# A change to a kernel

A Trainium2 kernel in raw Bass. Each change is traced through the code before it is run; then its result is given, and at the end why.

## The inputs

From the reference program:

~~~python
kernel_name = 'mk_sandwich_d2_jaxref_r8_893c63'
~~~

The reference program's inputs, by name, type and shape:

~~~text
L0_attn_x: float32 [4, 512, 256]
L0_attn_A_log: float32 [256, 16]
L0_attn_D: float32 [256]
L0_attn_W_xproj: float32 [96, 256]
L0_attn_W_dt: float32 [256, 64]
L0_attn_b_dt: float32 [256]
L0_ffn_gamma: float32 [256]
L0_ffn_beta: float32 [256]
L0_ffn_weight: float32 [256, 256]
L0_ffn_bias: float32 [256]
L0_ffn_alpha: float32 [256]
L1_attn_W_delta: float32 [256, 128]
L1_attn_W_dt: float32 [128, 256]
L1_attn_b_dt: float32 [256]
L1_attn_W_B: float32 [256, 16]
L1_attn_W_C: float32 [256, 16]
L1_attn_A_log: float32 [256, 16]
L1_attn_D: float32 [256]
L1_ffn_gate_w: float32 [16, 256]
L1_ffn_w1: float32 [16, 176, 256]
L1_ffn_w2: float32 [16, 256, 176]
L1_ffn_w3: float32 [16, 176, 256]
L1_ffn_sw1: float32 [352, 256]
L1_ffn_sw2: float32 [256, 352]
L1_ffn_sw3: float32 [352, 256]
~~~

## The kernel

This version passes the check below. Parts that the changes do not touch are left out, as marked.

~~~python
import concourse.bass as bass
from concourse import mybir
from contextlib import ExitStack
F32 = mybir.dt.float32
BF16 = mybir.dt.bfloat16
U32 = mybir.dt.uint32
ALU = mybir.AluOpType
ACT = mybir.ActivationFunctionType
AX = mybir.AxisListType
P = 128
D = 256
H = D // P
BATCH, SEQ = 4, 512
T = BATCH * SEQ
C = T // P
CQ = 4
Q = C // CQ
N = 16
RANK = (64, 128)
E = 16
ES = 18
INTER = 176
IR = INTER - P
SR = 2 * INTER - 2 * P
EPS = 1e-5
# ... lines 26 to 32 stand in the diff
SHARED_FIRST = 14
ZERO_TILES = 2
SHARED_CHUNKS, ROW_STORES = 4, 11
UNROLLED = LOADS + 10
def sandwich_kernel(nc, x, eye, a_log, d_skip, w_in, w_dt, b_dt, gamma, beta, weight, bias, alpha,
                    gate_wt, upper, counts, w13, w2, w2s, row_id, c_rows, x_sorted, y_tok, out):
    ctx = ExitStack()
    with ctx:
        def sb(name, shape, dt=F32):
            return ctx.enter_context(nc.sbuf_tensor(name, shape, dt))
        def sem(name):
            return ctx.enter_context(nc.semaphore(name))
        X = sb("residual", [P, C, D])
        tok_a = sb("tok_a", [P, C, D])
        feat_a = sb("feat_a", [P, H, T])
        arena = sb("arena", [P, 3 * H * T // 1])
        dtT = arena[:, 0:H * T].rearrange("p (h t) -> p h t", h=H)
        uT = arena[:, H * T:2 * H * T].rearrange("p (h t) -> p h t", h=H)
        state = arena[:, 2 * H * T:2 * H * T + STATE_RING * H * SEQ].rearrange("p (r t) -> p r t", r=STATE_RING)
        w2a = arena[:, 0:ES * D].rearrange("p (e d) -> p e d", e=ES)
        w2b = arena[:, ES * D:2 * ES * D].rearrange("p (e d) -> p e d", e=ES)
        w2_last = arena[0:SR, (ES + E) * D:(ES + E + 1) * D]
        d_diag = uT[:, 0, 0:H * P].rearrange("p (h d) -> p h d", h=H)
        ring_end = (CREP_RING + 2 * H) * SEQ
        rings = sb("rings", [P, ring_end + 2 * T])
        crep = rings[:, 0:CREP_RING * SEQ].rearrange("p (r t) -> p r t", r=CREP_RING)
        bcT = rings[0:2 * N, ring_end:ring_end + T]
        v_ring = rings[:, ring_end:ring_end + V_RING * CQ * D].rearrange("p (r c d) -> p r c d", r=V_RING, c=CQ)
        dtpT = rings[:, ring_end + T:ring_end + 2 * T]
        bc_rows = [dtpT[RANK[0]:RANK[0] + 2 * N, :], bcT]
        f_moe = rings[:, 0:C * D].rearrange("p (c d) -> p c d", c=C)
        tile_x = rings[:, C * D:C * D + LOADS * D].rearrange("p (r d) -> p r d", r=LOADS)
        tile_y = rings[:, C * D + LOADS * D:C * D + 2 * LOADS * D].rearrange("p (r d) -> p r d", r=LOADS)
        tile_xT = rings[:, C * D + 2 * LOADS * D:C * D + (2 * LOADS + 2) * D]\
            .rearrange("p (r h t) -> p r h t", r=2, h=H)
        w13_sb = sb("w13_sb", [P, H, ES, 2 * INTER])
        ident = sb("ident", [P, P])
# ... lines 70 to 74 left out
        wdt_sb = [sb(f"wdt_sb{l}", [RANK[l], D]) for l in range(2)]
        bdt_sb = [sb(f"bdt_sb{l}", [P, H]) for l in range(2)]
        gamma_sb, beta_sb, bias_sb, alpha_sb = (sb(f"{n}_sb", [P, H]) for n in ("gamma", "beta", "bias", "alpha"))
        fw_sb = sb("fw_sb", [P, H, D])
        fw_sign = sb("fw_sign", [P, H, D], BF16)
        fw_signT = sb("fw_signT", [P, H, D], BF16)
        gatew_sb = sb("gatew_sb", [P, H, E])
# ... lines 82 to 93 stand in the diff
        cut = [0]
        def part(*shape):
            size = 1
            for n in shape:
                size *= n
            view = route[:, cut[0]:cut[0] + size]
            cut[0] += size
            return view.rearrange("p (a b) -> p a b", a=shape[0])
# ... lines 102 to 109 stand in the diff
        inv_at = C * D + 2 * LOADS * D + 2 * D
        inv_p1 = rings[:, inv_at:inv_at + C * P // 2].bitcast(BF16).rearrange("p (c i) -> p c i", c=C)
        inv_p0 = [r.bitcast(BF16).rearrange("p (c i) -> p c i", c=C // 2)
                  for r in (rings[:, inv_at + C * P // 2:inv_at + 3 * C * P // 4],
                            route[:, 3 * C * E + 2 * C * TILES:3 * C * E + 2 * C * TILES + C * P // 4])]
        inv_p = [(inv_p0[0], slice(0, C // 2)), (inv_p0[1], slice(C // 2, C)), (inv_p1, slice(0, C))]
        mix_diag = [rings[:, inv_at + n * P:inv_at + (n + 1) * P] if n < 12 else route[:, (n - 12) * P:(n - 11) * P]
                    for n in range(2 * C)]
        slot_part = sb("slot_part", [P, 2, C], U32)
# ... lines 119 to 129 stand in the diff
        std = sb("std", [P, C])
        rstd, shift = sb("rstd", [P, C]), sb("shift", [P, C])
        std_y, std_r, rstd_y, rstd_r, minus_rstd = (sb(n, [P, C]) for n in ("std_y", "std_r", "rstd_y", "rstd_r", "minus_rstd"))
        scaled_bias = sb("scaled_bias", [P, H])
# ... lines 134 to 139 left out
        top8i = sb("top8i", [P, C, 8], U32)
        top2 = sb("top2", [P, C, 2])
        late = sb("late", [P, 2 * INTER + 4 * INTER + 8 * P])
        silu = late[:, 0:2 * INTER].rearrange("p (k i) -> p k i", k=2)
        gated = late[:, 2 * INTER:6 * INTER].rearrange("p (k i) -> p k i", k=2)
        gatedT = late[:, 6 * INTER:].rearrange("p (k a t) -> p k a t", k=2, a=4)
        abar_pair = [x.rearrange("p (r h t) -> p r h t", r=2, h=H) for x in
                     (rings[:, CREP_RING * SEQ:ring_end], late[:, 0:2 * H * SEQ])]
        early = w13_sb[:, :, :, :].rearrange("p h e i -> p (h e i)")
        a_signT = early[:, C * D:3 * C * D // 2].bitcast(BF16).rearrange("p (h t) -> p h t", h=H)
        w_buf = early[:, 2 * C * D:3 * C * D].rearrange("p (h t) -> p h t", h=H)
        both = [ctx.enter_context(nc.psum_tensor(f"both{i}", [P, H * SEQ], F32)) for i in range(B_RING)]
        bank = [both[i // H][:, i % H * SEQ:(i % H + 1) * SEQ] for i in range(H * B_RING)]
        bank += [ctx.enter_context(nc.psum_tensor(f"bank{i}", [P, 512], F32)) for i in range(H * B_RING, 8)]
        ysum = bank[4:6]
        ysum_of = [bank[4:6], bank[6:8]]
        work = bank[6:8]
        turn_bank = [work, bank[4:6], bank[0:2]]
# ... lines 158 to 165 left out
        dve_done = sem("dve_done")
# ... lines 167 to 196 left out
            sem(n) for n in ("fsign_in", "fsign_out", "fwT_ready", "fwT_copied"))
        ffn_ready = sem("ffn_ready")
        gate_ready, sm_in, sm_out = sem("gate_ready"), sem("sm_in"), sem("sm_out")
        up_ready, silu_ready, gated_ready, gT_ready, gT_copied, moe_ready, moe_copied = (
# ... lines 201 to 206 stand in the diff
        xt_ready, xt_copied, tup_ready, tsilu_ready, tgated_ready, tgT_ready, tgT_copied, ty_ready, ty_copied = (
            sem(n) for n in ("xt_ready", "xt_copied", "tup_ready", "tsilu_ready", "tgated_ready", "tgT_ready",
                             "tgT_copied", "ty_ready", "ty_copied"))
        y_loaded = [[sem(f"y_loaded{k}{q}") for q in range(Q)] for k in range(2)]
# ... lines 211 to 236 left out
        last = first_y + [("x_stat", 0), ("turn", 0), ("y_add", 3), ("turn", 1), ("x_stat", 1), ("gate", 0), ("turn", 2),
                ("x_stat", 2), ("gate", 1), ("pick", 0), ("turn", 3), ("x_stat", 3), ("gate", 2), ("pick", 1),
                ("gate", 3), ("pick", 2), ("x_norm", 0)]
        combine = [("gates", 1), ("gates", 2), ("m_add", 0), ("m_add", 1), ("m_stat", 0), ("m_stat", 1), ("m_norm", 0),
                   ("m_stat", 2), ("m_norm", 1), ("m_stat", 3), ("m_norm", 2), ("m_stat", 4), ("m_norm", 3), ("m_out", 2),
# ... lines 242 to 247 stand in the diff
            return ysum_of[c // CQ % 2][c % CQ // 2][:, c % 2 * D:(c % 2 + 1) * D]
        def norm_of(name):
            return {"y_add": (tok_a, tok_a, y_normed), "f_norm": (tok_a, X, g_normed),
                    "x_norm": (tok_a, X, x_normed), "m_norm": (f_moe, f_moe, m_normed)}[name]
        def f_out(c):
            return f_bank[c // CQ % 2][c % CQ // 2][:, c % 2 * D:(c % 2 + 1) * D]
# ... lines 254 to 258 left out
        def _(sp):
            def load_x(q):
                g = slice(q * CQ, (q + 1) * CQ)
                sp.dma_start(X[:, g, :], x.rearrange("(c p) d -> p c d", p=P)[:, g, :]).then_inc(ld_x[q], 16)
# ... lines 263 to 267 left out
            sp.dma_start(ident[:, :], eye).then_inc(ld_ident, 16)
# ... lines 269 to 281 left out
            sp.dma_start(counts_sb[:, :], counts.partition_broadcast(P)).then_inc(ld_gate, 16)
            sp.dma_start(row_sb[:, :], row_id).then_inc(ld_gate, 16)
            x_tiles = x_sorted.rearrange("(t p) d -> t p d", p=P)
            def store_c(l):
                for q in range(Q):
                    t = slice(q * SEQ, (q + 1) * SEQ)
# ... lines 288 to 305 left out
            for s in range(STEPS):
# ... lines 307 to 309 left out
                if s % 2 == 0:
                    for e in range(s // 2 * ES // (STEPS // 2), (s // 2 + 1) * ES // (STEPS // 2)):
                        sp.dma_start(w13_sb[:, :, e, :], w13[e].rearrange("(h p) i -> p h i", p=P)).then_inc(ld_w13, 16)
            sp.wait_ge(state_free, 2 * STEPS)
            sp.dma_start(w2a[:, E:ES, :], w2s[0:2 * P, :].rearrange("(k p) d -> p k d", p=P)).then_inc(ld_w2, 16)
            sp.dma_start(w2_last, w2s[2 * P:2 * INTER, :]).then_inc(ld_w2, 16)
            sp.dma_start(w2a[:, 0:E, :], w2[:, 0:P, :].rearrange("e p d -> p e d")).then_inc(ld_w2, 16)
            sp.dma_start(w2b[:, 0:E, :], w2[:, P:2 * P, :].rearrange("e p d -> p e d")).then_inc(ld_w2, 16)
            sp.wait_ge(sorted_ready, 16 * 2 * C)
            for i in range(TILES):
                if i >= LOADS:
                    sp.wait_ge(xt_ready, i - LOADS + 1)
                sp.dma_start(tile_x[:, i % LOADS, :], x_sorted[i * P:(i + 1) * P, :]).then_inc(x_loaded[i % LOADS], 16)
            for k in range(LOADS):
                sp.wait_ge(y_stored[k], 16 * len(range(k, TILES, LOADS)))
            for q in range(Q):
                for k in range(2):
                    first = TILES * P + k * T
                    sp.dma_start(y_k[k][:, q * CQ:(q + 1) * CQ, :],
                                 y_tok[first:first + T, :].rearrange("(p c) d -> p c d", p=P)[:, q * CQ:(q + 1) * CQ, :]).then_inc(y_loaded[k][q], 16)
            for c in (*range(0, CQ, 2), *range(2 * CQ, 3 * CQ, 2), *range(CQ, 2 * CQ, 2), *range(3 * CQ, C, 2)):
# ... lines 331 to 334 left out
                sp.dma_start(out.rearrange("(c p) d -> p c d", p=P)[:, c:c + 2, :], X[:, c:c + 2, :]).then_inc(stored, 16)
            sp.wait_ge(stored, 16 * C // 2)
        @block.vector
        def _(dve):
# ... lines 339 to 341 left out
            def done(ins, times=1):
                steps[0] += times
                return ins.then_inc(dve_done, 1)
            def settle():
                dve.wait_ge(dve_done, steps[0])
# ... lines 347 to 396 left out
            def stage(name, q, l):
# ... lines 398 to 410 left out
                elif name == "x_norm" and l < 2:
# ... lines 412 to 420 left out
                    for c in range(q * CQ, (q + 1) * CQ):
                        dve.tensor_scalar(tok_a[:, c, :], X[:, c, :], mom[:, c, 0:1], rstd[:, c:c + 1], ALU.subtract,
                                          ALU.mult).then_inc(norm_ready, 1)
# ... lines 424 to 429 left out
                elif name == "err":
                    if k == 0:
                        ffn_weights()
                    for h in range(H):
                        i = k * H + h + 1
                        dve.wait_ge(exp_ready, i)
                        dve.tensor_scalar(w_buf[:, h, t], uT[:, h, t], 1.0, None, ALU.add).then_inc(w_ready, 1)
                    for h in range(H):
                        i = k * H + h + 1
                        dve.wait_ge(w_ready, i)
                        dve.scalar_tensor_tensor(uT[:, h, t], w_buf[:, h, t], -1.0, uT[:, h, t], ALU.add,
                                                 ALU.subtract).then_inc(err_ready, 1)
# ... lines 442 to 446 left out
                elif name == "dt":
# ... lines 448 to 453 left out
                    for h in range(H):
                        dve.wait_ge(ln_ready, k * H + h + 1)
                        dve.tensor_tensor(dtT[:, h, t], dtT[:, h, t], w_buf[:, h, t], ALU.add).then_inc(dt_ready, 1)
                    for h in range(H - 1):
                        dve.wait_ge(dt_ready, k * H + h + 1)
                        dve.tensor_tensor(uT[:, h, t], dtT[:, h, t], feat_a[:, h, t], ALU.mult).then_inc(u0_ready, 1)
# ... lines 460 to 472 left out
                elif name == "f_norm" and q < 2:
# ... lines 474 to 476 left out
                    for c in range(q * CQ, (q + 1) * CQ):
                        dve.tensor_scalar(tok_a[:, c, :], X[:, c, :], mom[:, c, 0:1], rstd[:, c:c + 1], ALU.subtract,
                                          ALU.mult).then_inc(g_first, 1)
# ... lines 480 to 497 left out
                elif name == "pick":
# ... lines 499 to 520 left out
                    dve.tensor_tensor(picked[:, g, :], onehot[0][:, g, :], onehot[1][:, g, :], ALU.add).then_inc(onehot_ready, 1)
            def ssm_weights(l):
                dve.wait_ge(ld_ssm[l], 32)
                dve.wait_ge(a_exp_ready, l + 1)
                dve.tensor_scalar(a_sb[l][:, :, :], a_sb[l][:, :, :], -1.0, None, ALU.mult).then_inc(a_ready, 1)
# ... lines 526 to 546 left out
            def scan(l):
                settle()
                base = l * STEPS
                dve.wait_ge(edge_ready, len(abar_pair))
                for s in range(STEPS):
# ... lines 552 to 556 left out
                    if s < STEPS - 1:
                        dve.tensor_tensor_scan(h_s, decay_s.rearrange("p h t -> p (h t)"), both[s % B_RING][:, :],
                                               0.0, ALU.mult, ALU.add).then_inc(h_ready, 1)
                    else:
                        dve.tensor_tensor_scan(h_s[:, 0:SEQ], decay_s[:, 0], bank[s % B_RING * H][:, :],
                                               0.0, ALU.mult, ALU.add).then_inc(half_scanned, 1)
                        dve.tensor_tensor_scan(h_s[:, SEQ:H * SEQ], decay_s[:, 1], bank[s % B_RING * H + 1][:, :],
                                               0.0, ALU.mult, ALU.add).then_inc(h_ready, 1)
                    if s == STEPS - 2:
# ... lines 566 to 568 left out
                        else:
                            y_scale(slice(0, 2 * CQ), 2)
# ... lines 571 to 574 left out
            def ffn_weights():
                dve.wait_ge(ld_ident, 16)
                dve.tensor_copy(ident_bf[:, :], ident[:, :]).then_inc(fsign_in, 1)
# ... lines 578 to 580 left out
                settle()
                for h in range(H):
                    done(dve.bn_aggr(mom[:, C - H + h, :], st6[:, C - H + h, :]))
                settle()
                for h in range(H):
                    ins = dve.tensor_scalar(fw_sb[:, h, :], fw_sb[:, h, :], mom[:, C - H + h, 0:1], None, ALU.subtract)
                ins.then_inc(fsign_in, 1)
                dve.wait_ge(fsign_in, 2)
                dve.tensor_tensor(scaled_bias[:, :], bias_sb[:, :], alpha_sb[:, :], ALU.mult).then_inc(bias_ready, 1)
            dve.memset(zeros[:, :], 0.0).then_inc(zeros_ready, 1)
            dve.memset(ones[:, :], 1.0)
# ... lines 592 to 599 left out
            for name, q in last:
                stage(name, q, 2)
            shared_done = [0]
            def shared_gates(n):
                for i in range(shared_done[0], shared_done[0] + n):
# ... lines 605 to 607 left out
                    dve.scalar_tensor_tensor(gated[:, c % 2, g * INTER:(g + 1) * INTER], bank[g][:, INTER:2 * INTER],
                                             x_scale[:, c:c + 1], silu[:, g, :], ALU.mult, ALU.mult).then_inc(gated_ready, 1)
                shared_done[0] += n
            shared_gates(2)
            dve.wait_ge(prefix_ready, 1)
# ... lines 613 to 629 stand in the diff
                                   chunk_end.rearrange("p e c -> p c e"), ALU.add))
            shared_gates(2)
            settle()
            for k in range(2):
                done(dve.tensor_tensor(slot_k, slot, onehot[k], ALU.mult))
                settle()
# ... lines 636 to 647 stand in the diff
            settle()
            done(dve.tensor_copy(slot_tile[:, :, :], slot_part[:, :, :]))
            settle()
            for k in range(2):
                done(dve.scalar_tensor_tensor(slot_row[:, k, :], slot_tile[:, k, :], -float(P), slot_f[:, k, :], ALU.mult, ALU.add))
            settle()
            for k in range(2):
                for part_p, g in inv_p[2 * k:2 * k + 2]:
                    n = g.stop - g.start
                    done(dve.tensor_tensor(part_p, iota_p.unsqueeze(1).to_broadcast([P, n, P]),
                                           slot_row[:, k, g].unsqueeze(2).to_broadcast([P, n, P]), ALU.is_equal))
                shared_gates(2)
                done(dve.tensor_tensor(inv_tile[:, k, :, TILES:], iota_tile.unsqueeze(1).to_broadcast([P, C, TILES]),
                                       slot_tile[:, k, :].unsqueeze(2).to_broadcast([P, C, TILES]), ALU.is_equal))
                settle()
                dve.tensor_tensor(inv_tile[:, k, :, 0:TILES], inv_tile[:, k, :, TILES:],
                                  row_low.unsqueeze(2).to_broadcast([P, C, TILES]), ALU.mult).then_inc(inverse_in, 1)
                dve.wait_ge(inverse_in, 2 * k + 1)
                dve.tensor_scalar(inv_tile[:, k, :, TILES:], inv_tile[:, k, :, TILES:], row_high[:, k:k + 1], None,
                                  ALU.mult).then_inc(inverse_in, 1)
                shared_gates(2)
            def token_rows():
                dve.wait_ge(inverse_ready, 1)
                done(dve.tensor_copy(inv_sb[:, :], work[1][:, 0:TILES]))
                settle()
                done(dve.scalar_tensor_tensor(inv_sb[:, :], work[1][:, TILES:2 * TILES], float(P), inv_sb[:, :], ALU.mult, ALU.add))
# ... lines 674 to 679 stand in the diff
            softmax()
# ... lines 681 to 686 stand in the diff
                                  ALU.mult).then_inc(tgated_ready, 1)
            def tile_out(at, i):
                if i >= LOADS:
                    dve.wait_ge(y_stored[i % LOADS], at.stored(i))
                dve.wait_ge(ty_ready, at(i + 1))
                dve.tensor_copy(tile_y[:, i % LOADS, :], ysum[i % 2][:, 0:D]).then_inc(ty_copied, 1)
            def tile_step(at, i):
                if i >= 0:
# ... lines 695 to 709 stand in the diff
            tile_out(Tile(), TILES - 1)
            for name, q in combine:
                if name == "m_add":
                    dve.wait_ge(moe_copied, (q + 1) * CQ)
                    for k in range(2):
                        dve.wait_ge(y_loaded[k][q], 16)
                        for c in range(q * CQ, (q + 1) * CQ):
                            dve.scalar_tensor_tensor(f_moe[:, c, :], y_k[k][:, c, :], weights[:, c, k:k + 1], f_moe[:, c, :],
                                                           ALU.mult, ALU.add).then_inc(rows_added, 1)
# ... lines 719 to 721 left out
                elif name == "m_stat":
# ... lines 723 to 727 left out
                    settle()
# ... lines 729 to 735 left out
                else:
                    for c in range(mix_part[q].start, mix_part[q].stop, 2):
                        dve.wait_ge(m_normed, c + 2)
                        dve.tensor_tensor(X[:, c:c + 2, :], X[:, c:c + 2, :], f_moe[:, c:c + 2, :], ALU.add).then_inc(out_ready, 1)
        @block.scalar
        def _(act):
# ... lines 742 to 747 left out
            def normalise(name, q, l):
                norms[0] += 1
                act.wait_ge(scale_ready, norms[0])
                g = mix_part[q] if name == "m_norm" else slice(q * CQ, (q + 1) * CQ)
                if name == "y_add" and l == 2:
                    act.activation(minus_rstd[:, g], rstd[:, g], ACT.Copy, scale=-1.0).then_inc(minus_ready, 1)
# ... lines 754 to 759 left out
                for c in range(g.start, g.stop):
                    y = last_y(c) if name == "y_add" and q >= 2 else mix(c) if name == "m_norm" and q >= mixed_first else src[:, c, :]
                    if name == "y_add" and l == 1:
                        ins = act.activation(dst[:, c, :], y, ACT.Copy, scale=rstd_y[:, c:c + 1])
# ... lines 764 to 766 left out
            def row_norm(c):
                act.wait_ge(x_scaled, c // CQ + 1)
                act.activation(tok_a[:, c, :], X[:, c, :], ACT.Copy, scale=x_scale[:, c:c + 1]).then_inc(rows_normed, 1)
            def stage(name, q, l):
                g = slice(q * CQ, (q + 1) * CQ)
                t = slice(q * SEQ, (q + 1) * SEQ)
# ... lines 773 to 786 left out
                elif name == "turn":
                    for h in range(H):
                        act.wait_ge(tr_ready, k * H + h + 1)
                        act.activation(feat_a[:, h, t], turn_bank[l][h][:, :], ACT.Copy).then_inc(tr_copied, 1)
                elif name == "proj":
                    act.wait_ge(proj_ready, 2 * k + 1 - Q if l else k + 1)
                    r = RANK[1] if l else RANK[0] + 2 * N
                    act.activation(dtpT[0:r, t], bank[0][0:r, :], ACT.Copy).then_inc(proj_copied, 1)
                elif name == "bc":
                    act.wait_ge(proj_ready, 2 * k + 2 - Q)
                    act.activation(bcT[:, t], bank[1][0:2 * N, :], ACT.Copy).then_inc(bc_copied, 1)
# ... lines 798 to 822 left out
                elif name == "u_turn":
                    if l == 0 and q == 0:
                        act.wait_ge(fwT_ready, 1)
                        act.activation(fw_signT[:, :, :], bank[1][:, 0:D].bitcast(BF16).rearrange("p (h d) -> p h d", h=H),
                                       ACT.Copy).then_inc(fwT_copied, 1)
# ... lines 828 to 830 left out
                    for j in range(2):
                        act.wait_ge(utr_ready, k * 2 + j + 1)
                        act.activation(tok_a[:, q * CQ + 2 * j:q * CQ + 2 * j + 2, :],
                                       u_bank[l][j][:, :].rearrange("p (c d) -> p c d", c=2), ACT.Copy).then_inc(utr_copied, 1)
# ... lines 835 to 878 left out
            def scan(l):
                act.wait_ge(utr_copied, (l + 1) * Q * 2)
                for s in range(V_RING, STEPS, 2):
                    input_part(l, s)
                    input_part(l, s + 1)
                    if s == PAIR + SUM_LAG + 1:
                        act.wait_ge(state_free, l * STEPS + PAIR)
                        for j in range(2):
                            c = CQ + 2 * j
                            act.activation(tok_a[:, c:c + 2, :], ysum_of[1][j][:, :].rearrange("p (c d) -> p c d", c=2), ACT.Copy)\
# ... lines 889 to 892 left out
            def first_norms(l):
                act.preload_act_table_set("sqrt_and_others")
                for b in range(2):
                    root(slice(b * CQ, (b + 1) * CQ), moments("y", l)[0:2])
# ... lines 897 to 904 left out
            for name, q in last:
                if name not in ("y_stat", "y_add") or q >= 2:
                    stage(name, q, 2)
            def mix_weights(first):
                if first == 2 * CQ * mixed_first:
                    act.wait_ge(weights_ready, 1)
                    act.wait_ge(inverse_ready, 1)
                for n in range(first, min(first + 2, 2 * C)):
                    ins = act.activation(mix_diag[n], ident[:, :], ACT.Copy, scale=weights[:, n // 2, n % 2:n % 2 + 1])
                    if n % (2 * CQ) == 2 * CQ - 1:
                        ins.then_inc(mix_ready, 1)
            def shared(lo, hi):
                for c in range(lo, hi + 2):
                    if c < hi:
                        for g in range(2):
                            act.wait_ge(up_ready, 2 * c + g + 1)
                            act.wait_ge(x_scaled, c // CQ + 1)
                            act.activation(silu[:, g, :], bank[g][:, 0:INTER], ACT.Silu, scale=x_scale[:, c:c + 1])\
                               .then_inc(silu_ready, 1)
                    if lo <= c - 1 < hi:
                        k = (c - 1) % 2
                        act.wait_ge(gT_ready, c)
                        act.activation(gatedT[:, k, 0:2, :], bank[2 + k][:, 0:2 * P].rearrange("p (a b) -> p a b", a=2), ACT.Copy)
                        act.activation(gatedT[0:SR, k, 2, :], bank[2 + k][0:SR, 2 * P:3 * P], ACT.Copy).then_inc(gT_copied, 1)
                        if c == C:
                            act.preload_act_table_set("sqrt_and_others")
                    if c - 2 >= lo:
# ... lines 932 to 936 left out
                        act.activation(f_moe[:, c - 2, :], ysum[c % 2][:, 0:D], ACT.Copy).then_inc(moe_copied, 1)
                        if c == SHARED_FIRST - 1:
                            stage("softmax", 0, 2)
                            act.preload_act_table_set("silu_and_others")
                    if lo == 0:
                        for r in range(CQ + 2 * c, min(CQ + 2 * c + 2, C)):
                            row_norm(r)
# ... lines 944 to 949 stand in the diff
                    act.activation(silu[:, (i + 1) % 2, :], bank[(i + 1) % 2][:, 0:INTER], ACT.Silu).then_inc(tsilu_ready, 1)
# ... lines 951 to 956 stand in the diff
            shared(0, SHARED_FIRST)
            run_tiles(act, tile_step, 0)
            shared(SHARED_FIRST, C)
            for name, q in combine[1:]:
                stage(name, q, 2)
        @block.gpsimd
        def _(pool):
            def product(l):
                for s in range(STEPS):
                    pool.wait_ge(crep_loaded[s % CREP_RING], 16 * (l * STEPS // CREP_RING + s // CREP_RING + 1))
                    if s == STEPS - 1:
                        pool.wait_ge(half_scanned, l + 1)
                        h_first = state[:, s % STATE_RING, 0:SEQ]
                        pool.tensor_tensor(h_first, h_first, crep[:, s % CREP_RING, :], ALU.mult).then_inc(half_ready, 1)
                        pool.wait_ge(h_ready, l * STEPS + s + 1)
                        h_second = state[:, s % STATE_RING, SEQ:H * SEQ]
                        pool.tensor_tensor(h_second, h_second, crep[:, s % CREP_RING, :], ALU.mult).then_inc(hc_ready, 1)
# ... lines 974 to 976 left out
                    c_row = crep[:, s % CREP_RING, :].unsqueeze(1).to_broadcast([P, H, SEQ])
                    pool.tensor_tensor(h_both, h_both, c_row, ALU.mult).then_inc(hc_ready, 1)
            def stage(name, q, l):
                g = slice(q * CQ, (q + 1) * CQ)
                if name == "y_add":
                    if l == 1 and q == 2:
                        pool.wait_ge(g_first, 2 * CQ)
                    for c in range(q * CQ, (q + 1) * CQ):
                        pool.wait_ge(y_normed, (l - 1) * C + c + 1)
                        pool.tensor_tensor(X[:, c, :], X[:, c, :], tok_a[:, c, :], ALU.add).then_inc(y_added, 1)
                elif name == "dt":
                    k = l * Q + q
                    t = slice(q * SEQ, (q + 1) * SEQ)
                    pool.wait_ge(dt_ready, (k + 1) * H)
                    pool.tensor_tensor(uT[:, H - 1, t], dtT[:, H - 1, t], feat_a[:, H - 1, t], ALU.mult).then_inc(u_ready, 1)
# ... lines 992 to 999 left out
            for name, q in last:
                stage(name, q, 2)
            pool.wait_ge(h_ready, 2 * STEPS)
            pool.memset(gatedT[:, :, :, :], 0.0).then_inc(gT_cleared, 1)
            pool.wait_ge(sorted_zeroed, 16 * TILES)
            for k in range(2):
                pool.wait_ge(slots_ready, k + 1)
                for c in range(C):
# ... lines 1008 to 1010 left out
                    pool.indirect_dma_start(out=x_sorted, out_offset=bass.IndirectOffsetOnAxis(ap=slot_u[k][:, c:c + 1], axis=0),
                                            in_=tok_a[:, c, :], in_offset=None).then_inc(sorted_ready, 16)
            pool.wait_ge(rows_ready, 1)
            for i in range(TILES):
                pool.wait_ge(ty_copied, i + 1)
                pool.indirect_dma_start(out=y_tok, out_offset=bass.IndirectOffsetOnAxis(ap=dest[:, i:i + 1], axis=0),
                                        in_=tile_y[:, i % LOADS, :], in_offset=None).then_inc(y_stored[i % LOADS], 16)
            for c in range(0, 2 * CQ, 2):
                pool.wait_ge(m_normed, c + 2)
                pool.tensor_tensor(X[:, c:c + 2, :], X[:, c:c + 2, :], f_moe[:, c:c + 2, :], ALU.add).then_inc(sum_ready, 1)
        @block.tensor
        def _(pe):
# ... lines 1023 to 1147 left out
            def scan(l):
# ... lines 1149 to 1164 left out
                def total(s):
# ... lines 1166 to 1179 left out
                    for h in range(H):
                        if s == STEPS - 1:
                            pe.wait_ge(hc_ready, base + s + 1) if h else pe.wait_ge(half_ready, l + 1)
                        for j in range(CQ):
                            ins = pe.matmul(y_part(b, j, h), state[:, s % STATE_RING, h * SEQ + j * P:h * SEQ + (j + 1) * P],
                                            ident[:, :], start=n == 0 and h == 0 and j % 2 == 0, stop=n == N - 1, is_transpose=True,
# ... lines 1186 to 1201 left out
            def weight_turns():
                pe.wait_ge(fsign_out, 1)
                for i in range(H):
                    for h in range(H):
                        o = bank[1][:, 0:D].bitcast(BF16)[:, i * D + h * P:i * D + (h + 1) * P]
                        ins = pe.transpose(o, fw_sign[:, h, i * P:(i + 1) * P], ident_bf[:, :])
                ins.then_inc(fwT_ready, 1)
            def b_columns(l):
                pe.wait_ge(bc_copied if l else proj_copied, Q)
                lo = 0 if l else RANK[0]
                for c in range(C):
                    ins = pe.transpose(bank[0][:, c * 2 * N:(c + 1) * 2 * N], bc_rows[l][:, c * P:(c + 1) * P],
                                       ident[lo:lo + 2 * N, lo:lo + 2 * N])
# ... lines 1215 to 1223 left out
            for name, q in last:
                stage(name, q, 2)
            def up(xT, e, k):
                for h in range(H):
                    ins = pe.matmul(bank[k][:, 0:2 * INTER], xT[h], w13_sb[:, h, e, :], start=h == 0, stop=h == H - 1)
                return ins
# ... lines 1230 to 1238 stand in the diff
                pe.matmul(work[1][:, 0:C * E], ones[:, :], picked.rearrange("p c e -> p e c"), start=True, stop=True)\
                  .then_inc(prefix_ready, 1)
            def inverse():
                pe.wait_ge(inverse_in, 4)
                for k in range(2):
                    for c in range(C):
                        ins = pe.matmul(work[1][:, 0:2 * TILES], (inv_p1[:, c, :] if k else inv_p0[c // (C // 2)][:, c % (C // 2), :]), inv_tile[:, k, c, :],
                                        start=k == 0 and c == 0, stop=k == 1 and c == C - 1)
                ins.then_inc(inverse_ready, 1)
            def shared(lo, hi):
                for c in range(lo, hi + 2):
                    if c >= hi and lo == 0:
                        tiles_begin(c)
# ... lines 1252 to 1257 stand in the diff
                            if c:
                                pe.wait_ge(gated_ready, 2 * c - 1 + g)
                            up([feat_a[:, h, c * P:(c + 1) * P] for h in range(H)], E + g, g).then_inc(up_ready, 1)
                    if c == 0:
# ... lines 1262 to 1267 left out
                    if lo <= c - 1 < hi:
                        k = (c - 1) % 2
                        pe.wait_ge(gated_ready, 2 * c)
                        for a in range(3):
                            m = P if a < 2 else SR
                            ins = pe.transpose(bank[2 + k][0:m, a * P:(a + 1) * P], gated[:, k, a * P:a * P + m], ident[:, :])
                        ins.then_inc(gT_ready, 1)
                    if c - 2 >= lo:
# ... lines 1276 to 1279 left out
                        o = mix(c - 2) if lo else ysum[k][:, 0:D]
                        pe.matmul(o, gatedT[:, k, 0, :], w2a[:, E, :], start=lo == 0 or c - 2 == lo, stop=False,
                                  skip_group_check=lo > 0)
                        pe.matmul(o, gatedT[:, k, 1, :], w2a[:, E + 1, :], start=False, stop=False, skip_group_check=lo > 0)
                        ins = pe.matmul(o, gatedT[0:SR, k, 2, :], w2_last, start=False, stop=lo == 0, skip_group_check=lo > 0)
                        if lo == 0:
                            ins.then_inc(moe_ready, 1)
            def shared_part(q):
                for c in range(mix_part[q].start, mix_part[q].stop):
                    pe.matmul(mix(c), ident[:, :], f_moe[:, c, :], start=c % 2 == 0, stop=False, skip_group_check=True)
# ... lines 1290 to 1295 left out
                                        skip_group_check=True)
                ins.then_inc(mixed, 1)
            expert_reg = [pe.alloc_register(f"expert{k}") for k in range(LOADS)]
            def expert(i):
# ... lines 1300 to 1311 stand in the diff
                    for h in range(H):
                        if h and i >= 3:
                            pe.wait_ge(ty_copied, at(i - 2))
                        ins = pe.transpose(work[j % 2][:, h * P:(h + 1) * P], tile_x[:, j % LOADS, h * P:(h + 1) * P], ident[:, :])
# ... lines 1316 to 1322 stand in the diff
                if i >= 1:
                    tile_down(at, i - 1)
            def tile_down(at, i):
                if i >= TILES - 3:
                    pe.wait_ge(ty_copied, i - 1)
# ... lines 1328 to 1334 stand in the diff
            shared(0, SHARED_FIRST)
            run_tiles(pe, tile_step, 0)
            shared(SHARED_FIRST, C)
            for q in range(mixed_first, len(mix_part)):
# ... lines 1339 to 1350 left out
class Tile:
    def __init__(self, m=None):
        self.m = m
    def __call__(self, i):
        return i if self.m is None else self.m * LOADS + i
    def loaded(self, i):
        n = 16 * (i // LOADS + 1)
        return n if self.m is None else self.m * 16 + n
    def stored(self, i):
        n = 16 * (i // LOADS)
        return n if self.m is None else self.m * 16 + n
    def slice(self, i):
        return slice(i, i + 1) if self.m is None else bass.ds(self.m * LOADS + i, 1)
def run_tiles(engine, step, begin=-2):
    first = UNROLLED
    rounds = (TILES - 2 - first) // LOADS
    for i in range(begin, first):
        step(Tile(), i)
    with engine.Fori(0, rounds) as m:
        for k in range(LOADS):
            step(Tile(m), first + k)
    for i in range(first + rounds * LOADS, TILES):
        step(Tile(), i)
def kernel(**inputs):
    import numpy as np
# ... lines 1376 to 1378 left out
    i = {k: np.asarray(v) for k, v in inputs.items()}
    sw1, sw3 = (i[f"L1_ffn_{n}"].reshape(ES - E, INTER, D) for n in ("sw1", "sw3"))
    w1, w3 = (np.concatenate([i[f"L1_ffn_{n}"], s]) for n, s in (("w1", sw1), ("w3", sw3)))
    arrays = {
        "x": i["L0_attn_x"].reshape(T, D),
        "eye": np.eye(P, dtype=np.float32),
        "a_log0": i["L0_attn_A_log"], "a_log1": i["L1_attn_A_log"],
        "d_skip0": i["L0_attn_D"].reshape(H, P).T, "d_skip1": i["L1_attn_D"].reshape(H, P).T,
        "w_in0": i["L0_attn_W_xproj"].T,
        "w_in1": np.concatenate([i["L1_attn_W_delta"], i["L1_attn_W_B"], i["L1_attn_W_C"]], axis=1),
        "w_dt0": i["L0_attn_W_dt"].T, "w_dt1": i["L1_attn_W_dt"],
        "b_dt0": i["L0_attn_b_dt"].reshape(H, P).T, "b_dt1": i["L1_attn_b_dt"].reshape(H, P).T,
# ... lines 1391 to 1397 stand in the diff
        "w13": np.concatenate([w1, w3], axis=1).transpose(0, 2, 1), "w2": np.pad(i["L1_ffn_w2"].transpose(0, 2, 1), ((0, 0), (0, 2 * P - INTER), (0, 0))),
        "w2s": i["L1_ffn_sw2"].T,
    }
    arrays = {k: np.ascontiguousarray(v) for k, v in arrays.items()}
# ... lines 1402 to 1405 left out
    ap["out"] = nc.dram_tensor("out", (T, D), F32, kind="ExternalOutput").ap()
    ap["c_rows"] = [nc.dram_tensor(f"c_rows{l}", (N, T), F32, kind="Internal").ap() for l in range(2)]
    ap["x_sorted"] = nc.dram_tensor("x_sorted", (TILES * P, D), F32, kind="Internal").ap()
    ap["y_tok"] = nc.dram_tensor("y_tok", ((TILES + 2 * C) * P, D), F32, kind="Internal").ap()
    sandwich_kernel(nc, **ap)
    r = launch(nc, [arrays], core_ids=[0])
    return r.results[0]["out"].reshape(BATCH, SEQ, D)
~~~

## The check

Each version is built for the chip and then run in the instruction-level simulator with its race detector on. The run must end, and the outputs must be finite and agree with the reference within bounds. A version can fail by a data race, a semaphore race, a deadlock, NaN or inf, wrong values, a read of memory that it has not written, or a refusal by the build. The simulator fills memory that was never written with NaN and refuses most reads of bytes that still belong to an earlier tile.

## Change 1, to the kernel above

~~~diff
--- before.py
+++ after.py
@@ -26,7 +26,10 @@
 STEPS = BATCH * N
 STATE_RING, ABAR_RING, CREP_RING, V_RING, B_RING = 4, 4, 4, 4, 2
 PAIR = 2 * N
-TILES = 2 * T // P + E - 1
+UNIT = P // 2
+UNIT_BITS = 6
+UNITS = 2 * T // UNIT + E - 1
+TILES = (UNITS + 1) // 2
 LOADS = 4
 SUM_LAG = 3
 INVERSE_AT = 11
@@ -82,12 +85,11 @@
         upper_sb = sb("upper_sb", [P, P])
         ones = sb("ones", [P, P])
         zeros = sb("zeros", [P, D])
-        counts_sb = sb("counts_sb", [P, 2 * E + TILES + E * C + P])
+        counts_sb = sb("counts_sb", [P, E + TILES + E * C + P])
         iota_e = counts_sb[:, 0:E]
-        iota_rows = counts_sb[:, E:2 * E]
-        iota_tile = counts_sb[:, 2 * E:2 * E + TILES]
-        not_first = counts_sb[:, 2 * E + TILES:2 * E + TILES + E * C]
-        iota_p = counts_sb[:, 2 * E + TILES + E * C:2 * E + TILES + E * C + P]
+        iota_tile = counts_sb[:, E:E + TILES]
+        not_first = counts_sb[:, E + TILES:E + TILES + E * C]
+        iota_p = counts_sb[:, E + TILES + E * C:E + TILES + E * C + P]
         row_sb = sb("row_sb", [P, 3 + C])
         row_high, row_low = row_sb[:, 1:3], row_sb[:, 3:3 + C]
         route = arena[:, 2 * ES * D:]
@@ -102,8 +104,6 @@
         onehot = [part(C, E), part(C, E)]
         picked = part(C, E)
         chunk_end = part(E, C)
-        more_rows = part(E, E)
-        past_end = part(TILES, E)
         slot = part(C, E)
         slot_k = part(C, E)
         inv_tile = route[:, 3 * C * E:3 * C * E + 2 * C * TILES].bitcast(BF16).rearrange("p (k c i) -> p k c i", k=2, c=C)
@@ -119,11 +119,16 @@
         slot_tile, slot_row = (sb(n, [P, 2, C]) for n in ("slot_tile", "slot_row"))
         inv_sb, spare_sb = (sb(n, [P, TILES]) for n in ("inv_sb", "spare_sb"))
         dest = sb("dest", [P, TILES], U32)
-        tiles_e, tile_end, row0 = (sb(n, [P, E]) for n in ("tiles_e", "tile_end", "row0"))
+        units_u = sb("units_u", [P, E], U32)
+        units_e, unit_end, unit0, past_end = (sb(n, [P, E]) for n in ("units_e", "unit_end", "unit0", "past_end"))
+        unit_expert, unit_diag = sb("unit_expert", [P, 1]), sb("unit_diag", [P, P])
         slot_f = sb("slot_f", [P, 2, C])
         slot_u = [sb(f"slot_u{k}", [P, C], U32) for k in range(2)]
-        tile_ef = sb("tile_ef", [P, TILES])
-        tile_e = sb("tile_e", [P, TILES], U32)
+        half_e = [sb(f"half_e{a}", [P, TILES], U32) for a in range(2)]
+        staged = tok_a.rearrange("p c d -> p (c d)")
+        staged_up = staged[:, 0:2 * H * 2 * INTER].rearrange("p (r h e i) -> p r h e i", r=2, h=H, e=1)
+        staged_down = staged[:, 4 * H * INTER:4 * H * INTER + 4 * D].rearrange("p (r k e d) -> p r k e d", r=2, k=2, e=1)
+        w2_both = arena[:, 0:2 * ES * D].rearrange("p (k e d) -> p k e d", k=2, e=ES)
         y_k = [tok_a, w13_sb[:, 0].rearrange("p e i -> p (e i)")[:, 0:C * D].rearrange("p (c d) -> p c d", c=C)]
         st6 = sb("st6", [P, C, 6])
         mom, mom_y, mom_r = (sb(n, [P, C, 2]) for n in ("mom", "mom_y", "mom_r"))
@@ -201,6 +206,8 @@
             sem(n) for n in ("up_ready", "silu_ready", "gated_ready", "gT_ready", "gT_copied", "moe_ready", "moe_copied"))
         onehot_ready, prefix_ready, slots_ready, experts_ready = (
             sem(n) for n in ("onehot_ready", "prefix_ready", "slots_ready", "experts_ready"))
+        units_in, units_turned = sem("units_in"), sem("units_turned")
+        up_staged, down_staged = sem("up_staged"), sem("down_staged")
         zeros_ready, sorted_zeroed, sorted_ready = sem("zeros_ready"), sem("sorted_zeroed"), sem("sorted_ready")
         x_loaded = [sem(f"x_loaded{k}") for k in range(LOADS)]
         y_stored = [sem(f"y_stored{k}") for k in range(LOADS)]
@@ -242,6 +249,8 @@
                    ("m_norm", 4), ("m_out", 3), ("m_out", 4)]
         mixed_first = 2
         mix_part = [slice(0, CQ), slice(CQ, 2 * CQ), slice(2 * CQ, 3 * CQ), slice(3 * CQ, 3 * CQ + 2), slice(3 * CQ + 2, C)]
+        def expert_rows_out():
+            return work[0][:, C * E:C * E + 2 * TILES].rearrange("p (i a) -> p i a", a=2)
         def mix(c):
             return mixed_in[c // CQ][c % CQ // 2][:, c % 2 * D:(c % 2 + 1) * D]
         def last_y(c):
@@ -613,17 +622,18 @@
             chunk_count = work[1][:, 0:C * E]
             done(dve.tensor_tensor_scan(chunk_end.rearrange("p e c -> p (e c)"), not_first, chunk_count, 0.0, ALU.mult, ALU.add))
             settle()
-            done(dve.tensor_tensor(more_rows, chunk_end[:, :, C - 1:C].to_broadcast([P, E, E]),
-                                   iota_rows.unsqueeze(1).to_broadcast([P, E, E]), ALU.is_gt))
+            done(dve.tensor_scalar(units_u[:, :], chunk_end[:, :, C - 1], float(UNIT - 1), None, ALU.add))
             settle()
-            done(dve.tensor_reduce(tiles_e[:, :], more_rows, AX.X, ALU.add))
             done(dve.tensor_tensor(chunk_end, chunk_end, chunk_count.rearrange("p (e c) -> p e c", e=E), ALU.subtract))
+            done(dve.tensor_scalar(units_u[:, :], units_u[:, :], UNIT_BITS, None, ALU.logical_shift_right))
             settle()
-            done(dve.tensor_tensor_scan(tile_end[:, :], ones[:, 0:E], tiles_e[:, :], 0.0, ALU.mult, ALU.add))
+            done(dve.tensor_copy(units_e[:, :], units_u[:, :]))
             settle()
-            done(dve.tensor_tensor(row0[:, :], tile_end[:, :], tiles_e[:, :], ALU.subtract))
+            done(dve.tensor_tensor_scan(unit_end[:, :], ones[:, 0:E], units_e[:, :], 0.0, ALU.mult, ALU.add))
             settle()
-            done(dve.scalar_tensor_tensor(chunk_end, row0[:, :].unsqueeze(2).to_broadcast([P, E, C]), float(P), chunk_end,
+            done(dve.tensor_tensor(unit0[:, :], unit_end[:, :], units_e[:, :], ALU.subtract))
+            settle()
+            done(dve.scalar_tensor_tensor(chunk_end, unit0[:, :].unsqueeze(2).to_broadcast([P, E, C]), float(UNIT), chunk_end,
                                           ALU.mult, ALU.add))
             settle()
             done(dve.tensor_tensor(slot, work[0][:, 0:C * E].rearrange("p (c e) -> p c e", c=C),
@@ -636,12 +646,11 @@
                 done(dve.tensor_reduce(slot_f[:, k, :], slot_k, AX.X, ALU.add))
                 settle()
                 dve.tensor_copy(slot_u[k][:, :], slot_f[:, k, :]).then_inc(slots_ready, 1)
-            done(dve.tensor_tensor(past_end, tile_end[:, :].unsqueeze(1).to_broadcast([P, TILES, E]),
-                                   iota_tile.unsqueeze(2).to_broadcast([P, TILES, E]), ALU.is_le))
+            done(dve.tensor_scalar(past_end[:, :], unit_end[:, :], row_sb[:, 0:1], None, ALU.is_le))
             settle()
-            done(dve.tensor_reduce(tile_ef[:, :], past_end, AX.X, ALU.add))
+            done(dve.tensor_reduce(unit_expert[:, :], past_end[:, :], AX.X, ALU.add))
             settle()
-            dve.tensor_scalar(tile_e[:, :], tile_ef[:, :], float(E - 1), None, ALU.min).then_inc(experts_ready, 1)
+            dve.tensor_scalar(unit_diag[:, :], ident[:, :], unit_expert[:, 0:1], None, ALU.mult).then_inc(units_in, 1)
             shared_gates(2)
             for k in range(2):
                 done(dve.tensor_scalar(slot_part[:, k, :], slot_u[k][:, :], 7, None, ALU.logical_shift_right))
@@ -674,6 +683,10 @@
                 done(dve.scalar_tensor_tensor(spare_sb[:, :], work[1][:, TILES:2 * TILES], 0.0, spare_sb[:, :], ALU.is_equal, ALU.mult))
                 settle()
                 dve.tensor_tensor(dest[:, :], inv_sb[:, :], spare_sb[:, :], ALU.add).then_inc(rows_ready, 1)
+                dve.wait_ge(units_turned, 1)
+                for a in range(2):
+                    dve.tensor_scalar(half_e[a][:, :], expert_rows_out()[:, :, a], float(E - 1), None, ALU.min)\
+                       .then_inc(experts_ready, 1)
             done(dve.tensor_scalar(spare_sb[:, :], iota_tile, float(P), row_sb[:, 0:1], ALU.mult, ALU.add))
             shared_gates(2 * INVERSE_AT + 2 - shared_done[0])
             token_rows()
@@ -681,6 +694,14 @@
             def tile_in(at, i):
                 dve.wait_ge(xt_ready, at(i + 1))
                 dve.tensor_copy(tile_xT[:, i % 2].rearrange("p h t -> p (h t)"), work[i % 2][:, 0:D]).then_inc(xt_copied, 1)
+            second_reg = [dve.alloc_register(f"second{k}") for k in range(LOADS)]
+            def stage_up(at, i):
+                if i == 0:
+                    dve.wait_ge(experts_ready, 2)
+                    dve.wait_ge(sorted_ready, 16 * 2 * C)
+                dve.reg_load(second_reg[i % LOADS], half_e[1][0:1, at.slice(i)])
+                e = dve.snap(second_reg[i % LOADS], min_val=0, max_val=E - 1)
+                dve.tensor_copy(staged_up[:, i % 2], w13_sb[:, :, bass.ds(e, 1), :]).then_inc(up_staged, 1)
             def tile_gate(at, i):
                 dve.wait_ge(tsilu_ready, at(i + 1))
                 dve.tensor_tensor(gated[:, i % 2, 0:INTER], silu[:, i % 2, :], bank[i % 2][:, INTER:2 * INTER],
@@ -695,15 +716,16 @@
                     tile_gate(at, i)
                 if i + 2 < TILES:
                     tile_in(at, i + 2)
+                    stage_up(at, i + 2)
                 if at.m is None and i == 0:
                     softmax_sums()
-                elif at.m is None and 1 <= i <= Q:
-                    restore(i - 1)
+                elif at.m is None and 1 <= i <= C // 2:
+                    restore(2 * i - 2)
                 if i >= 1:
                     tile_out(at, i - 1)
-            def restore(q):
+            def restore(first):
                 dve.wait_ge(rows_normed, C)
-                for c in range(q * CQ, (q + 1) * CQ):
+                for c in range(first, first + 2):
                     done(dve.tensor_scalar(X[:, c, :], X[:, c, :], mean_in[:, c:c + 1], None, ALU.add))
             shared_gates(2 * SHARED_FIRST - shared_done[0])
             run_tiles(dve, tile_step)
@@ -944,6 +966,14 @@
             def turned_out(k):
                 act.activation(gatedT[:, k, 0, :], bank[2 + k][:, 0:P], ACT.Copy)
                 return act.activation(gatedT[0:IR, k, 3, :], bank[2 + k][0:IR, P:2 * P], ACT.Copy)
+            second_reg = [act.alloc_register(f"second_down{k}") for k in range(LOADS)]
+            def stage_down(at, i):
+                if i == 0:
+                    act.wait_ge(experts_ready, 2)
+                    act.wait_ge(sorted_ready, 16 * 2 * C)
+                act.reg_load(second_reg[i % LOADS], half_e[1][0:1, at.slice(i)])
+                e = act.snap(second_reg[i % LOADS], min_val=0, max_val=E - 1)
+                act.activation(staged_down[:, i % 2], w2_both[:, :, bass.ds(e, 1), :], ACT.Copy).then_inc(down_staged, 1)
             def tile_step(at, i):
                 if 0 <= i + 1 < TILES:
                     act.wait_ge(tup_ready, at(i + 2))
@@ -951,6 +981,7 @@
                 if i >= 0:
                     act.wait_ge(tgT_ready, at(i + 1))
                     turned_out(i % 2).then_inc(tgT_copied, 1)
+                    stage_down(at, i)
                 if at.m is None and 2 <= i < UNROLLED:
                     mix_weights(2 * CQ * mixed_first + 2 * (i - 2))
             act.wait_ge(gT_cleared, 1)
@@ -1230,9 +1261,20 @@
             def turn(k):
                 pe.transpose(bank[2 + k][:, 0:P], gated[:, k, 0:P], ident[:, :])
                 return pe.transpose(bank[2 + k][0:IR, P:2 * P], gated[:, k, P:INTER], ident[:, :])
-            def down(o, e, k, first, last):
-                pe.matmul(ysum[o][:, 0:D], gatedT[:, k, 0, :], w2a[:, e, :], start=first, stop=False)
-                return pe.matmul(ysum[o][:, 0:D], gatedT[:, k, 3, :], w2b[:, e, :], start=False, stop=last)
+            token_halves = [slice(0, UNIT), slice(UNIT, P)]
+            def up_halves(e, k):
+                for h in range(H):
+                    for t, w in zip(token_halves, (w13_sb[:, h, e, :], staged_up[:, k, h])):
+                        ins = pe.matmul(bank[k][t, 0:2 * INTER], tile_xT[:, k, h, t], w, start=h == 0, stop=h == H - 1)
+                return ins
+            def down_halves(e, k):
+                for a in range(2):
+                    for t, w in zip(token_halves, ((w2a, w2b)[a][:, e, :], staged_down[:, k, a])):
+                        ins = pe.matmul(ysum[k][t, 0:D], gatedT[:, k, 3 * a, t], w, start=a == 0, stop=a == 1)
+                return ins
+            def unit_experts():
+                pe.wait_ge(units_in, 1)
+                pe.matmul(work[0][:, C * E:C * E + P], ones[:, :], unit_diag[:, :], start=True, stop=True).then_inc(units_turned, 1)
             def expert_rows():
                 pe.wait_ge(onehot_ready, Q - 1)
                 pe.matmul(work[0][:, 0:C * E], upper_sb[:, :], picked.rearrange("p c e -> p (c e)"), start=True, stop=True)
@@ -1252,6 +1294,7 @@
                     if hi == C and c == lo:
                         tile_down(Tile(), TILES - 1)
                     if c == INVERSE_AT + 1 and lo == 0:
+                        unit_experts()
                         inverse()
                     if c < hi:
                         for g in range(2):
@@ -1300,12 +1343,12 @@
                 return pe.snap(expert_reg[i % LOADS], min_val=0, max_val=E - 1)
             def tiles_begin(at_chunk):
                 if at_chunk == SHARED_FIRST:
-                    pe.wait_ge(experts_ready, 1)
+                    pe.wait_ge(experts_ready, 2)
                     pe.wait_ge(rows_ready, 1)
                 tile_step(Tile(), at_chunk - SHARED_FIRST - 2)
             def tile_step(at, i):
                 if 0 <= i + 1 < TILES:
-                    pe.reg_load(expert_reg[(i + 1) % LOADS], tile_e[0:1, at.slice(i + 1)])
+                    pe.reg_load(expert_reg[(i + 1) % LOADS], half_e[0][0:1, at.slice(i + 1)])
                 if i + 2 < TILES:
                     j = i + 2
                     pe.wait_ge(x_loaded[j % LOADS], at.loaded(j))
@@ -1316,7 +1359,8 @@
                     ins.then_inc(xt_ready, 1)
                 if 0 <= i + 1 < TILES:
                     pe.wait_ge(xt_copied, at(i + 2))
-                    up([tile_xT[:, (i + 1) % 2, h, :] for h in range(H)], bass.ds(expert(i + 1), 1), (i + 1) % 2).then_inc(tup_ready, 1)
+                    pe.wait_ge(up_staged, at(i + 2))
+                    up_halves(bass.ds(expert(i + 1), 1), (i + 1) % 2).then_inc(tup_ready, 1)
                 if i >= 0:
                     pe.wait_ge(tgated_ready, at(i + 1))
                     turn(i % 2).then_inc(tgT_ready, 1)
@@ -1328,7 +1372,8 @@
                 elif at.m is None and i < 2:
                     pe.wait_ge(moe_copied, SHARED_FIRST - 1 + i)
                 pe.wait_ge(tgT_copied, at(i + 1))
-                down(i % 2, bass.ds(expert(i), 1), i % 2, True, True).then_inc(ty_ready, 1)
+                pe.wait_ge(down_staged, at(i + 1))
+                down_halves(bass.ds(expert(i), 1), i % 2).then_inc(ty_ready, 1)
             pe.wait_ge(ld_w13, 16 * ES)
             pe.wait_ge(ld_w2, 64)
             stay_busy(6, bank[1])
@@ -1391,7 +1436,7 @@
         "weight": i["L0_ffn_weight"],
         **{n: i[f"L0_ffn_{n}"].reshape(H, P).T for n in ("gamma", "beta", "bias", "alpha")},
         "gate_wt": i["L1_ffn_gate_w"].T, "upper": np.triu(np.ones((P, P), np.float32), 1),
-        "counts": np.concatenate([np.arange(E), P * np.arange(E), np.arange(TILES),
+        "counts": np.concatenate([np.arange(E), np.arange(TILES),
                                   np.arange(E * C) % C != 0, np.arange(P)]).astype(np.float32),
         "row_id": np.array([[p, TILES + p * C // P, TILES + T // P + p * C // P, *(p * C % P + np.arange(C))] for p in range(P)],
                            np.float32),
~~~

### Trace

1. The diff in order.
- Constants: `UNIT`=64, `UNITS`=4096/64+15=79, `TILES`=40 (was 47).
- `counts_sb` loses `iota_rows`. `more_rows` and `past_end` leave `route`.
- New SBUF: `units_u`, `units_e`, `unit_end`, `unit0`, `past_end`, `unit_expert`, `unit_diag`, `half_e`. Views `staged_up` and `staged_down` lie over `tok_a`, and `w2_both` over `arena`.
- Semaphores `units_in`, `units_turned`, `up_staged`, `down_staged`; view `expert_rows_out` on `work[0]` (bank 6).
- DVE: unit arithmetic, the diagonal, `half_e` in `token_rows`, `stage_up`, and `restore` by twos.
- ACT: `stage_down`.
- PE: `up_halves`, `down_halves`, `unit_experts`, with new waits.
- Host: `counts` loses `P * np.arange(E)`.

2. Shapes. `counts_sb` is 16+40+256+128=440 columns; the host concatenates the same 440 in the same order. `staged_up` takes 2*2*2*176=1408 elements and splits as 2*2*1*352=1408. `staged_down` starts at 4*2*176=1408 and takes 1024=2*2*1*256. Both fit in the 4096 columns of `tok_a`. `w2_both` splits 2*18*256, with k=0 equal to `w2a` and k=1 equal to `w2b`.

3. Route overlays. Parts now run: onehot 0:512, picked 512:768, chunk_end 768:1024, slot 1024:1280, slot_k 1280:1536. `inv_tile` is 768:2048 and the second `inv_p0` piece is 2048:2560; route has 12288-9216=3072 columns. Does `inv_tile` overwrite a live `slot`? It is written after both `slot_f` reductions, each followed by `settle()`. `past_end` has storage of its own. Closed.

4. Unit arithmetic. `chunk_end[:, :, C - 1]` is the inclusive count n of an expert. `units_u` = n+63 is written before the subtract that destroys the count, with `settle()` between. The shift by 6 gives ceil(n/64): n=0 gives 0, n=1 gives 1, n=64 gives 127>>6=1, n=65 gives 2. The shift and subtract touch different buffers. Copy, scan, subtract and multiply-add are each separated by `settle()`. The shift has U32 in and out, the form used for `slot_part`. The unit total is at most 79, so slots stay below 79*64=5056, inside 5120 rows.

5. Expert of a unit. `past_end` counts `unit_end[e] <= p`, as `row_sb[:, 0:1]` is p; `unit_expert[p]` is the expert of unit p. The diagonal times all-ones gives out[m,n] = `unit_expert[n]` in all partitions. Columns 256:336 viewed as (i a) give unit 2i+a in half a. Unused units give 16, clamped to 15. The DVE wait covering `row_sb` is in lines left out; nothing printed contradicts it.

6. Bank 6. Does `start=True` in `unit_experts` damage the rank results in columns 0:256? The Trainium skill's PSUM page says only the written-bits are cleared, not data; besides, `slot` read them before `units_in`. DVE reads 256:336 after `units_turned`. PE next writes `work[0]` in `tile_step(-2)`, behind `pe.wait_ge(experts_ready, 2)`. PE at c=12 runs `unit_experts()` then `inverse()`; DVE increments `units_in` before any `inverse_in`, and waits for `units_turned` only after `inverse_ready`. No cycle.

7. Reuse of `tok_a`. Its rows feed the scatter DMAs. `stage_up` and `stage_down` at i=0 wait for `sorted_ready` 16*2*16=512, the full count of 32 DMAs, so no partial sum can satisfy it. Those DMAs need the normalised rows from ACT, not any tile step, so there is no cycle. At the end SP reloads `tok_a` after all `y_stored`, 10 stores per slot; each follows `ty_copied`, hence `ty_ready`, hence the last reads of the staged buffers. The DVE reads of `w13_sb` are ahead of the same chain before `y_k[1]` overwrites it.

8. Loads. DVE reads `w13_sb` and ACT reads `w2_both` without their own load wait. `stage_up(0)` follows `xt_ready`, incremented by PE after `pe.wait_ge(ld_w13, 16 * ES)` and `ld_w2` 64; `stage_down(0)` follows `tgT_ready`. Expert indices stay within 0..15, and both w2 parts of those are loaded, zero padding included.

9. Staging rings. `stage_up(2)` writes slot 0 in DVE step 0 after `tile_gate(0)`, which waits `tsilu_ready` 1, after `tup_ready` 1 on the last up matmul of tile 0. Middle, tile 20: DVE step 18 waits `tsilu_ready` 19, so up(18) is done. Tile 39: step 37, count 38. `stage_down(2)` follows `tgT_ready` 3, from `turn(2)`, issued after down(0); the TensorE page says matmuls complete in program order. Closed.

10. Waits for staging. PE up(i+1) waits `up_staged` i+2, supplied in DVE step i-1. down(i) runs in PE step i+1 with `down_staged` i+1, supplied by ACT step i. Counts are one per tile, so the register-relative `at(...)` fits.

11. Loop bounds. `rounds`=(40-2-14)//4=6, so the loop covers 14..37, then 38 and 39. Step 37 handles tile 39 inputs: the last. down(36) is protected by `ty_copied` at(15)=20+15=35 with m=5, covering tile 34. down(37) waits 36, down(38) waits 37, down(39) waits 38. Ring parity holds since 14 and 4 are even.

12. Half matmuls. Outputs are partitions 0:64 and 64:128 of one bank, K=128, 352 or 256 columns, within 512. Does the second `start` erase the first half's open group? The zero region is bank x written quadrants; the halves own quadrants 0-1 and 2-3, so both groups accumulate. These are column tiles, not row tiles, and the skill's PSUM page permits different column tiles in one bank. The operand `tile_xT[:, k, h, t]` has 64 columns, matching the output. Whether the group check is quadrant-aware is not printed.

13. `down_halves` pairs `gatedT` part 0 with `w2a` and part 3 with `w2b`; `3 * a` gives this. Rows from 48 up in part 3 are zero from the pool memset. The staged k index has the same order.

14. `restore(2 * i - 2)` for i=1..8 covers chunks 0..15, all before 14 unrolled steps end. Its only buffer is X, consumed in the combine phase.

15. Host rows. `row_id` uses `TILES`; the largest high part is 40+16+15=71, exact in bf16. `spare_sb`, `x_sorted` and `y_tok` all follow `TILES`. The zeroing loop is left out; `sorted_zeroed` 16*TILES suggests one DMA per tile, unconfirmed.

16. Build questions. Net SBUF growth is about 100 columns, roughly 0.4 KiB; the total cannot be formed. Four semaphores are added to an unseen total. `tok_a.rearrange(...)` is called on the tensor itself where other lines index first; whether the handle accepts it is not settled by the printed lines. GPSIMD receives no new PSUM operand.

17. No definite fault was found. The riskiest new access is `staged_up` written over `tok_a`, closed by the `sorted_ready` wait of 512 and by `tile_gate` ordering. The remaining doubt is a refusal over the interleaved half groups, the handle call or unseen space. The forecast is a pass.

Verdict before the run: it passes the check (chance of passing: 77 in 100).

### Result

The version passed the check. It also gave the right result on a Trainium2 chip.

## Why change 1 passed

A near version failed with a data race:

~~~text
RaceCondition: Single-core race (core 0)
WRITE(arena) without proper synchronization with prior op READ(arena) which is DVE instruction #599, but this WRITE is only synchronized with DVE instructions through #598.
Prior Instruction I-1788 : DVE TensorScalarPtr wait:S[dve_done]>=202 out=[dt.uint32@units_u_set:[[16, 128], [1, 16]]] in=[dt.float32@arena_set+9999:[[12288, 128], [16, 16]], 63] op0=AluOpType.add reverse0=False op1=AluOpType.bypass reverse1=False apply_transpose=False is_tensor_scalar_addr=False is_scalar_tensor_tensor=False is_tensor_tensor_scan=False negate_second_output=False  update:S[dve_done]++1
[cut]
~~~

From that version to this one:

~~~diff
--- before.py
+++ after.py
@@ -624,6 +624,6 @@
             settle()
             done(dve.tensor_scalar(units_u[:, :], chunk_end[:, :, C - 1], float(UNIT - 1), None, ALU.add))
+            settle()
             done(dve.tensor_tensor(chunk_end, chunk_end, chunk_count.rearrange("p (e c) -> p e c", e=E), ALU.subtract))
-            settle()
             done(dve.tensor_scalar(units_u[:, :], units_u[:, :], UNIT_BITS, None, ALU.logical_shift_right))
             settle()
~~~

The easiest break is in the new unit arithmetic. The add reads `chunk_end[:, :, C - 1]` into `units_u`, and the subtract then overwrites all of `chunk_end`. The passing version puts `settle()` between them, so DVE waits until `dve_done` covers the add. The shift needs the same wait because it reads `units_u`. Subtract and shift touch different buffers, and the next `settle()` covers both.

The near version had that wait after the subtract. Its message names the prior read as I-1788, DVE instruction #599, writing `units_u` from `arena` at offset 9999. That is 9216 for the start of `route`, 768 for `chunk_end` and 15 for `C - 1`, with step 16. The message does not name the writer; it is likely the subtract, ordered only through #598.

The deciding rule, that queue order alone does not clear a VectorE instruction's read before a later VectorE instruction's overwrite, comes from the message. The Trainium skill's VectorE page measures stale data for read-after-write only. It says that the next operation does not start until the pipe empties, but also that one which is not held starts earlier, so harm to the near version on a chip is neither shown nor excluded; not run.

The staged weights over `tok_a` are kept right by `wait_ge(sorted_ready, 16 * 2 * C)`, the full 512, on both DVE and ACT.

The trace in hindsight. The forecast was right. Step 4 decided it: it placed the `settle()` between the count's read and "the subtract that destroys the count", exactly the line the near version lacked. Steps 7 and 9 close the staging risks.

Step 14 is false in "Its only buffer is X": `restore` also reads `mean_in[:, c:c + 1]`. Its chunks, 0 to 15, are right.

Step 5 rested on a left-out wait for `row_sb`, and step 15 on a left-out zeroing loop. Steps 12 and 16 left open the group check on the interleaved halves, `tok_a.rearrange` on the tensor itself, SBUF space and four more semaphores. The build and the pass settle these for this version, and the separate chip run gave the right result.

To carry over. When a change makes a VectorE instruction read a buffer that the following one overwrites in place, check that a completion wait stands between the two, not merely after both.
